# A change to a kernel

A Trainium2 kernel in raw Bass. Each change is traced through the code before it is run; then its result is given, and at the end why.

## The inputs

From the reference program:

~~~python
kernel_name = 'mk_perceiver_d1_seqx_r4_df94c9'
~~~

The reference program's inputs, by name, type and shape:

~~~text
x: float32 [1, 128, 256]
ctx_1024: float32 [1, 12544, 256]
L0_xattn_ln_l_w: float32 [256]
L0_xattn_ln_l_b: float32 [256]
L0_xattn_ln_c_w: float32 [256]
L0_xattn_ln_c_b: float32 [256]
L0_xattn_Wq: float32 [256, 1024]
L0_xattn_Wkv: float32 [256, 2048]
L0_xattn_Wo: float32 [1024, 256]
L0_xattn_bo: float32 [256]
L0_attn_Wq: float32 [256, 256]
L0_attn_bq: float32 [256]
L0_attn_Aq: float32 [8, 256]
L0_attn_Bq: float32 [256, 8]
L0_attn_Wk: float32 [256, 256]
L0_attn_bk: float32 [256]
L0_attn_Ak: float32 [8, 256]
L0_attn_Bk: float32 [256, 8]
L0_attn_Wv: float32 [256, 256]
L0_attn_bv: float32 [256]
L0_attn_Av: float32 [8, 256]
L0_attn_Bv: float32 [256, 8]
L0_attn_Wo: float32 [256, 256]
L0_attn_bo: float32 [256]
L0_attn_Ao: float32 [8, 256]
L0_attn_Bo: float32 [256, 8]
L0_ffn_weight: float8_e4m3fn [256, 256]
L0_ffn_weight_scale: float32 []
L0_ffn_bias: float32 [256]
~~~

## The kernel

This version passes the check below. Parts that the changes do not touch are left out, as marked.

~~~python
from contextlib import ExitStack
import numpy as np
import concourse.bass as bass
from concourse import mybir
ALU = mybir.AluOpType
ACT = mybir.ActivationFunctionType
AX_X = mybir.AxisListType.X
F32 = mybir.dt.float32
F32R = mybir.dt.float32r
BF16 = mybir.dt.bfloat16
U8 = mybir.dt.uint8
U16 = mybir.dt.uint16
I32 = mybir.dt.int32
FP16 = mybir.dt.float16
P = 128
EPS = 1e-5
FP8_MAX = 448.0
LORA_SCALE = 2.0
def perceiver_layer(
    nc, x, ctx, ln_l_w, ln_l_b, ln_c_w, ln_c_b, Wq, Wkv, Wo, bo,
    aWq, abq, aAq, aBq, aWk, abk, aAk, aBk, aWv, abv, aAv, aBv, aWo, abo, aAo, aBo,
    f_weight, f_scale, f_bias, out,
):
    _, N, D = x.shape
    S = ctx.shape[1]
    INNER = Wq.shape[1]
    H = 16
    DH = INNER // H
    KD = D // P
    MI = INNER // P
    TILES = S // P
    PAIRS = TILES // 2
    PASSES = 2
    HP = H // PASSES
    CH = 2
    CW = HP * P // CH
    HC = HP // CH
    ALL = PASSES * TILES
    SCALE = DH ** -0.5
    EXP_LO, EXP_HI = (float(np.float32(np.exp(np.float64(s)))) for s in (-11.0, 11.0))
    AH = 16
    AD = D // AH
    R = aAq.shape[0]
    HT = P // AD
    VW = DH + 1
    HB = 512 // VW
    assert N == P and S == TILES * P and TILES == 2 * PAIRS and D == 2 * P
    with ExitStack() as stack:
        def sb(name, shape, dt=F32):
            return stack.enter_context(nc.sbuf_tensor(name, shape, dt))
        def sem(name):
            return stack.enter_context(nc.semaphore(name))
        bank = [stack.enter_context(nc.psum_tensor(f"bank{n}", [P, 512], F32)) for n in range(8)]
# ... lines 54 to 59 left out
        ones_row = ones[0:1, 0:P]
# ... lines 61 to 63 left out
        head_mask = sb("head_mask", [P, HT])
# ... lines 65 to 86 left out
        cT_lo = [sb(f"cT_lo{b}", [P, KD, P], F32R) for b in range(2)]
        ex = [sb(f"ex{c}", [P, CW]) for c in range(CH)]
        p_hi = [[sb(f"p_hi{b}{c}", [P, CW], F32R) for c in range(CH)] for b in range(2)]
        p_lo = [[sb(f"p_lo{b}{c}", [P, CW], F32R) for c in range(CH)] for b in range(2)]
        sums = sb("sums", [P, KD, H * P])
        foldT = sb("foldT", [P, KD, D])
        neg_w_last = sb("neg_w_last", [P, 1])
        av = sb("av", [P, AH, AD + 1])
        recip = sb("recip", [P, H])
        a_max = sb("a_max", [P, AH])
        a_recip = sb("a_recip", [P, AH])
        amax = sb("amax", [P, 1])
        f_xs = sb("f_xs", [P, 1])
        f_inv = sb("f_inv", [P, 1])
        f_row_scale = sb("f_row_scale", [P, 1])
        f_ws = sb("f_ws", [P, 1])
        f_q = sb("f_q", [P, D], BF16)
        f_qT = sb("f_qT", [P, KD, P], BF16)
        f_bytes = sb("f_bytes", [P, KD, D], U8)
        f_w = sb("f_w", [P, KD, D], BF16)
        f_wT = sb("f_wT", [P, KD, D], BF16)
        abq_col, abk_col = sb("abq_col", [P, KD]), sb("abk_col", [P, KD])
        flat = cT_all[:, :, :, :].rearrange("p t k q -> p (t k q)")
        end = [TILES * D]
        used = [0]
        def from_end(n):
            end[0] -= n
            return flat[:, end[0]:end[0] + n]
        def from_start(n, rows=P):
            used[0] += n
            return flat[0:rows, used[0] - n:used[0]]
        wq = from_end(KD * INNER).rearrange("p (k n) -> p k n", k=KD)
        wk = from_end(KD * INNER).rearrange("p (k n) -> p k n", k=KD)
        qTbd = from_end(MI * 2 * P).rearrange("p (m a q) -> p m a q", m=MI, a=2)
        wkT = from_end(MI * D).rearrange("p (m d) -> p m d", m=MI)
        PROLOGUE_TILE = end[0] // D
        att = wk[:, 0, :].rearrange("p (h d) -> p h d", h=H)
        attT = wk[:, 1, :].rearrange("p (m q) -> p m q", m=MI)
        akT = wkT.rearrange("p m d -> p (m d)").rearrange("p (k h t) -> p k h t", k=KD, h=HT)
        a_p = wq.rearrange("p k n -> p (k n)").rearrange("p (h t) -> p h t", h=AH)
        a_pT = qTbd.rearrange("p m a q -> p (m a) q")
        wv = from_start(KD * INNER).rearrange("p (k n) -> p k n", k=KD)
        wo = from_start(MI * D).rearrange("p (m n) -> p m n", m=MI)
# ... lines 130 to 134 left out
        abv_row, abo_row = from_start(D, 1), from_start(D, 1)
        f_b = from_start(D)
        LATE_TILE = -(-used[0] // D)
        wvE = from_start(KD * H * VW).rearrange("p (k h v) -> p k h v", k=KD, h=H)
        awE = [from_start(KD * D).rearrange("p (k n) -> p k n", k=KD) for n in range(4)]
        x1, hn, x2, x2b, fn, fv, f_pow, f_magic, f_sum, y = (
            sb(n, [P, D]) for n in ("x1", "hn", "x2", "x2b", "fn", "fv", "f_pow", "f_magic", "f_sum", "y"))
        hT, aqT, aoT = (sb(n, [P, KD, P]) for n in ("hT", "aqT", "aoT"))
# ... lines 143 to 152 left out
        s_const = sem("pool_constants_ready")
# ... lines 154 to 191 left out
        s_heads = sem("head_outputs_computed")
        s_lora = sem("loraA_scaled")
        s_awp = [sem(f"attn_weights_{n}_computed") for n in "qkvo"]
        s_awE = [sem(f"attn_weights_{n}_ready") for n in "qkvo"]
        s_recip = sem("denominators_inverted")
        s_att = sem("head_outputs_normalised")
        s_attTp = sem("head_outputs_transposed")
        s_attT0 = sem("attT_heads_0_7_ready")
        s_attT1 = sem("attT_heads_8_15_ready")
        s_xattn = sem("cross_attention_computed")
        s_hn = sem("h_normalised")
        s_hTp = sem("h_transposed")
        s_hT = sem("hT_ready")
        s_aqkp = sem("self_qk_computed")
        s_avp = sem("self_v_computed")
        s_aqT = sem("self_qT_ready")
        s_akT = sem("self_kT_ready")
        s_av = sem("self_v_ready")
        s_ascore = sem("self_scores_computed")
        s_amax = sem("self_max_ready")
        s_ashift = sem("self_scores_shifted")
        s_aexp = sem("self_exp_ready")
        s_apTp = sem("self_probs_transposed")
        s_apT_even = sem("self_probsT_even_banks_ready")
        s_apT_odd = sem("self_probsT_odd_banks_ready")
        s_apv = sem("self_outputs_computed")
        s_ao = sem("self_outputs_normalised")
        s_aoTp = sem("self_outputs_transposed")
        s_aoT = sem("self_outputsT_ready")
        s_attn = sem("self_attention_computed")
        s_fw = sem("fp8_weights_decoded")
        s_fwTp = sem("fp8_weights_transposed")
        s_fwT = sem("fp8_weightsT_ready")
        s_fq = sem("fp8_rows_rounded")
# ... lines 226 to 230 left out
        LATE = 16 * (3 + 4 * 3 + 4 + 3)
        COLS = 16 * 4
        def col(v):
            return v.rearrange("(k p) -> p k", p=P)
        def row(v):
            return v.rearrange("(a d) -> a d", a=1)
        def rows(w):
            return w.rearrange("(k p) n -> p k n", p=P)
        x_rows = x.rearrange("a n d -> (a n) d")
        out_rows = out.rearrange("a n d -> (a n) d")
        ctx_rows = ctx.rearrange("a s d -> (a s) d")
        wkv = rows(Wkv)
        block = stack.enter_context(nc.Block())
        UNROLL = 4
        LOOPED = (PAIRS - 1 - 2) // UNROLL * UNROLL
        def passes(eng, pair):
            for p in range(PASSES):
                pair(p, 0)
                with eng.Fori(1, 1 + LOOPED, UNROLL) as i:
                    for u in range(UNROLL):
                        pair(p, i + u)
                for i in range(1 + LOOPED, PAIRS):
                    pair(p, i)
        @block.sync
        def _(sp):
            sp.dma_start(x_sb[:, :], x_rows).then_inc(s_x, 16)
            sp.dma_start(wk[:, :, :], wkv[:, :, 0:INNER]).then_inc(s_wk, 16)
            for b in range(2):
                sp.dma_start(x_tile[b][:, :], ctx_rows[b * P:(b + 1) * P, :]).then_inc(s_tile[b], 16)
            sp.dma_start(wq[:, :, :], rows(Wq)).then_inc(s_wq, 16)
            def load(p, i):
                for b in range(2):
                    sp.wait_ge(s_z, 2 * (p * PAIRS + i) + b - 1)
                    sp.dma_start(x_tile[b][:, :], ctx_rows[bass.ds((2 * i + b) * P, P), :]).then_inc(s_tile[b], 16)
            def late(dst, src):
                sp.dma_start(dst, src, allow_slow_non_contiguous=True).then_inc(s_late, 16)
            scale_all = bass.AP(f_scale.tensor, 0, [[0, P], [1, 1]])
            bias_all = bass.AP(f_bias.tensor, 0, [[0, P], [1, D]])
            late_loads = [(wv, wkv[:, :, INNER:2 * INNER]), (wo, rows(Wo)), (bo_row, row(bo))]
            for n, (w, a, b_) in enumerate(((aWq, aAq, aBq), (aWk, aAk, aBk), (aWv, aAv, aBv), (aWo, aAo, aBo))):
                late_loads += [(aw[n], rows(w)), (aa[n], a), (abT[n], b_.rearrange("d r -> r d"))]
            late_loads += [(abq_col[:, :], col(abq)), (abk_col[:, :], col(abk)), (abv_row, row(abv)),
                           (abo_row, row(abo)), (f_bytes[:, :, :], rows(f_weight.bitcast(U8))),
                           (f_ws[:, :], scale_all), (f_b, bias_all)]
            assert 16 * len(late_loads) == LATE
            with sp.Fori(1, PAIRS) as i:
                load(0, i)
            FREE = LATE_TILE // 2 + 1
            load(1, 0)
            with sp.Fori(1, FREE + 1) as i:
                load(1, i)
            sp.wait_ge(s_cTsplit, TILES + LATE_TILE)
            at = 0
            for i in range(FREE + 1, FREE + 1 + 7):
                load(1, i)
                for dst, src in late_loads[at:at + 4]:
                    late(dst, src)
                at += 4
            assert at >= len(late_loads)
            with sp.Fori(FREE + 8, PAIRS) as i:
                load(1, i)
            sp.wait_ge(s_out, 16)
        @block.gpsimd
        def _(pool):
            steps = [0]
            def const_step(ins):
                steps[0] += 1
                ins.then_inc(s_pstep, 1)
                pool.wait_ge(s_pstep, steps[0])
            const_step(pool.memset(ident[:, :], 0.0))
            pool.affine_select(out=ident[:, :], in_=ident[:, :], compare_op=ALU.not_equal, fill=1.0, base=0,
                               pattern=[[-1, P]], channel_multiplier=1).then_inc(s_const, 1)
            pool.memset(neg_half[:, :], -0.5).then_inc(s_const, 1)
            pool.memset(qTbd[:, :, :, :], 0.0).then_inc(s_const, 1)
            def inv_sqrt(n):
                pool.wait_ge(s_var, n)
                pool.tensor_tensor(rstd[:, :], veps[:, :], neg_half[:, :], ALU.pow).then_inc(s_rstd, 1)
            def ctx_rstd(g, b):
                pool.wait_ge(s_cvar, g + 1)
                pool.tensor_tensor(c_rstd[b][:, :], c_veps[b][:, :], neg_half[:, :], ALU.pow).then_inc(s_crstd, 1)
            const_step(pool.memset(ones[:, :], 1.0))
            inv_sqrt(1)
            inv_sqrt(2)
            for b in range(2):
                const_step(pool.memset(z_hi[b][:, D - 1:D].bitcast(F32), 1.0))
                const_step(pool.memset(z_lo[b][:, D - 1:D].bitcast(F32), 0.0))
            const_step(pool.memset(last_row[:, :], 0.0))
            pool.affine_select(out=last_row[:, :], in_=last_row[:, :], compare_op=ALU.not_equal, fill=1.0,
                               base=-(P - 1), pattern=[[0, 1]], channel_multiplier=1).then_inc(s_const, 1)
            const_step(pool.memset(head_mask[:, :], 1.0))
            const_step(pool.affine_select(out=head_mask[:, :], in_=head_mask[:, :], compare_op=ALU.is_ge, fill=0.0,
                                          base=0, pattern=[[-AD, HT]], channel_multiplier=1))
            pool.affine_select(out=head_mask[:, :], in_=head_mask[:, :], compare_op=ALU.is_ge, fill=0.0,
                               base=AD - 1, pattern=[[AD, HT]], channel_multiplier=-1).then_inc(s_const, 1)
            pool.memset(av[:, :, AD:AD + 1], 1.0).then_inc(s_const, 1)
            pool.memset(foldT[:, 0, P:D], 0.0).then_inc(s_const, 1)
            def split_z(g, b, first=False):
                pool.wait_ge(s_z, g + 1)
                if not first:
                    pool.wait_ge(s_pv, CH * (g - 1))
                pool.tensor_tensor(z_hi[b][:, 0:D - 1], z[b][:, 0:D - 1], ones[:, 0:D - 1], ALU.mult).then_inc(s_zhi, 1)
                pool.wait_ge(s_zhi, g + 1)
                pool.tensor_tensor(z_lo[b][:, 0:D - 1], z[b][:, 0:D - 1], z_hi[b][:, 0:D - 1].bitcast(F32),
                                   ALU.subtract).then_inc(s_zsplit, 1)
            for g in range(3):
                ctx_rstd(g, g % 2)
            split_z(0, 0, first=True)
            def pair(p, i):
                for b in range(2):
                    g = 2 * (p * PAIRS + i) + b
                    last = p == PASSES - 1 and isinstance(i, int)
                    if not (last and g + 1 >= ALL):
                        split_z(g + 1, 1 - b, first=(p == 0 and isinstance(i, int) and g == 0))
                    if not (last and g + 3 >= ALL):
                        ctx_rstd(g + 3, 1 - b)
            passes(pool, pair)
            for n in range(2):
                inv_sqrt(3 + n)
        @block.tensor
        def _(pe):
            def mm3(dst, hi, lo, mhi, mlo, start, stop):
                pe.matmul(dst, hi, mhi, start=start, stop=False)
                pe.matmul(dst, hi, mlo, start=False, stop=False)
                return pe.matmul(dst, lo, mhi, start=False, stop=stop)
            def transpose_z(g, b, first=False):
                pe.wait_ge(s_z, g + 1)
                if not first:
                    pe.wait_ge(s_cT, g - 1)
                for k in range(KD):
                    ins = pe.transpose(tr_bank[b][:, k * P:(k + 1) * P], z[b][:, k * P:(k + 1) * P], ident[:, :])
                ins.then_inc(s_tr, 1)
            def scores(p, g, b, c, first=False):
                pe.wait_ge(s_cTsplit, g + 1)
                if not first:
                    pe.wait_ge(s_exp, CH * (g - 1) + c + 1)
                cols = slice(p * HP * P + c * CW, p * HP * P + (c + 1) * CW)
                for k in range(KD):
                    ins = mm3(sc_bank[c][:, :], cT_hi[b][:, k, :], cT_lo[b][:, k, :], qk_hi[:, k, cols],
                              qk_lo[:, k, cols], k == 0, k == KD - 1)
                ins.then_inc(s_scores, 1)
            def weighted_sum(g, b, c, start, stop, saved=0):
                pe.wait_ge(s_psplit, CH * g + c + 1)
                if c == 0:
                    pe.wait_ge(s_zsplit, g + 1)
                if saved:
                    pe.wait_ge(s_save[c], saved)
                for k in range(KD):
                    ks = slice(k * P, (k + 1) * P)
                    ins = mm3(acc[k][c][:, :], z_hi[b][:, ks], z_lo[b][:, ks], p_hi[b][c][:, :], p_lo[b][c][:, :],
                              start, stop)
                ins.then_inc(s_pv, 1)
            pe.wait_ge(s_const, 1)
            pe.wait_ge(s_wk, 16)
            for m in range(MI):
# ... lines 385 to 419 left out
            def pair(p, i):
                for b in range(2):
# ... lines 422 to 427 left out
                    for c in range(CH):
                        if c == 0 and p == 0 and not (static and i == PAIRS - 1):
                            transpose_z(g + 2, b)
                        if not (ended and g + 1 >= ALL):
                            scores(next_p, g + 1, 1 - b, c)
                        weighted_sum(g, b, c, first, last, saved=p * KD if first else 0)
            passes(pe, pair)
            pe.wait_ge(s_late, LATE)
# ... lines 436 to 438 left out
            for n in range(4):
                half, kd = n // 2, n % 2
                for k in range(KD):
                    ins = pe.matmul(bank[4 + n][:, :], foldT[:, k, kd * P:(kd + 1) * P],
                                    wv[:, k, half * 512:(half + 1) * 512], start=(k == 0), stop=(k == KD - 1))
                ins.then_inc(s_wvp, 1)
            for c in range(CH):
# ... lines 446 to 450 left out
                o = bank[h // HB][:, (h % HB) * VW:(h % HB + 1) * VW]
                for k in range(KD):
                    ins = pe.matmul(o, sums[:, k, h * P:(h + 1) * P], wvE[:, k, h, :], start=(k == 0),
                                    stop=(k == KD - 1))
                if h % HB == HB - 1 or h == H - 1:
                    ins.then_inc(s_heads, 1)
            def effective_weights(n):
                for k in range(KD):
                    for m in range(KD):
                        dst = bank[4 + n][:, k * D + m * P:k * D + (m + 1) * P]
                        pe.matmul(dst, aw[n][:, m, k * P:(k + 1) * P], ident[:, :], start=True, stop=False,
                                  is_transpose=True)
                        ins = pe.matmul(dst, aa[n][:, k * P:(k + 1) * P], abT[n][:, m * P:(m + 1) * P],
                                        start=False, stop=True)
                ins.then_inc(s_awp[n], 1)
            pe.wait_ge(s_lora, 1)
            effective_weights(2)
            pe.wait_ge(s_att, 3)
            for m in range(MI):
                ins = pe.transpose(bank[4 + m // 4][:, (m % 4) * P:(m % 4 + 1) * P],
                                   att[:, :, :].rearrange("p h d -> p (h d)")[:, m * P:(m + 1) * P], ident[:, :])
                if m % 4 == 3:
                    ins.then_inc(s_attTp, 1)
            effective_weights(3)
            pe.wait_ge(s_attT0, 1)
            pe.wait_ge(s_attT1, 1)
            for m in range(MI):
                pe.matmul(bank[0][:, 0:D], attT[:, m, :], wo[:, m, :], start=(m == 0), stop=False)
            pe.matmul(bank[0][:, 0:D], ones_row[:, :], bo_row[:, :], start=False, stop=True).then_inc(s_xattn, 1)
            effective_weights(0)
            effective_weights(1)
            pe.wait_ge(s_hn, 1)
            for k in range(KD):
                ins = pe.transpose(bank[1][:, k * P:(k + 1) * P], hn[:, k * P:(k + 1) * P], ident[:, :])
            ins.then_inc(s_hTp, 1)
            pe.wait_ge(s_hT, 1)
            for n in range(2):
                pe.wait_ge(s_awE[n], 1)
                for m in range(KD):
                    for k in range(KD):
                        ins = pe.matmul(bank[2 + n][:, m * P:(m + 1) * P], awE[n][:, k, m * P:(m + 1) * P],
                                        hT[:, k, :], start=(k == 0), stop=(k == KD - 1))
                ins.then_inc(s_aqkp, 1)
            pe.wait_ge(s_awE[2], 1)
            for k in range(KD):
                pe.matmul(bank[1][:, 0:D], hT[:, k, :], awE[2][:, k, :], start=(k == 0), stop=False)
            pe.matmul(bank[1][:, 0:D], ones_row[:, :], abv_row[:, :], start=False, stop=True).then_inc(s_avp, 1)
            pe.wait_ge(s_aqT, 1)
            for n in range(4):
                m, half = n // 2, n % 2
                pe.wait_ge(s_akT, m + 1)
                pe.matmul(bank[4 + n][:, :], aqT[:, m, :],
                          akT[:, m, 4 * half:4 * half + 4, :].rearrange("p h t -> p (h t)"),
                          start=True, stop=True).then_inc(s_ascore, 1)
            pe.wait_ge(s_av, 1)
            for n in range(4):
                pe.wait_ge(s_aexp, n + 1)
                for j in range(4):
                    ins = pe.transpose(bank[n][:, j * P:(j + 1) * P], a_p[:, 4 * n + j, :], ident[:, :])
                ins.then_inc(s_apTp, 1)
            for h in range(AH):
                if h % 4 == 0:
                    pe.wait_ge(s_apT_odd if h // 4 % 2 else s_apT_even, h // 8 + 1)
                ins = pe.matmul(bank[4][:, h * (AD + 1):(h + 1) * (AD + 1)], a_pT[:, h, :], av[:, h, :],
                                start=True, stop=True)
            ins.then_inc(s_apv, 1)
            pe.wait_ge(s_ao, 1)
            for k in range(KD):
                ins = pe.transpose(bank[5][:, k * P:(k + 1) * P],
                                   ao[:, :, :].rearrange("p h d -> p (h d)")[:, k * P:(k + 1) * P], ident[:, :])
            ins.then_inc(s_aoTp, 1)
            pe.wait_ge(s_aoT, 1)
            pe.wait_ge(s_awE[3], 1)
            for k in range(KD):
                pe.matmul(bank[6][:, 0:D], aoT[:, k, :], awE[3][:, k, :], start=(k == 0), stop=False)
            pe.matmul(bank[6][:, 0:D], ones_row[:, :], abo_row[:, :], start=False, stop=True).then_inc(s_attn, 1)
            pe.wait_ge(s_fw, 1)
            fw_bank = bank[7][:, :].bitcast(BF16)
# ... lines 529 to 544 left out
        def _(act):
            for dst, src in ((lat_w, ln_l_w), (lat_b, ln_l_b), (ctx_w, ln_c_w), (ctx_b, ln_c_b)):
                act.dma_start(dst[:, :], col(src), allow_slow_non_contiguous=True).then_inc(s_cols, 16)
            act.wait_ge(s_const, 2)
            act.activation(warm[:, :], neg_half[:, :], ACT.Exp)
            def store_cT(b, i):
                for k in range(KD):
                    ins = act.activation(cT_all[:, bass.ds(2 * i + b, 1), k, :],
                                         tr_bank[b][:, k * P:(k + 1) * P].unsqueeze(1), ACT.Identity,
                                         bias=ctx_b[:, k:k + 1], scale=ctx_w[:, k:k + 1])
                ins.then_inc(s_cT, 1)
            def exps(g, c, first=False, transposed=None):
                if transposed is not None:
                    act.wait_ge(s_tr, transposed)
                act.wait_ge(s_scores, CH * g + c + 1)
                if not first:
                    act.wait_ge(s_psplit, CH * (g - 1) + c + 1)
                act.activation(ex[c][:, :], sc_bank[c][:, :], ACT.Exp, scale=SCALE).then_inc(s_exp, 1)
            act.wait_ge(s_cols, COLS)
            act.wait_ge(s_latTp, 1)
            for k in range(KD):
                act.activation(latT[:, k, :], bank[4][:, k * P:(k + 1) * P], ACT.Identity, bias=lat_b[:, k:k + 1],
                               scale=lat_w[:, k:k + 1]).then_inc(s_latT, 1)
            for n in range(0, 4, 2):
                act.wait_ge(s_wkTp, n + 1)
                if n:
                    act.wait_ge(s_wkT, n)
                act.copy(wkT[:, 2 * n:2 * n + 2, :], bank[n][:, :].rearrange("p (m d) -> p m d", m=2))\
                   .then_inc(s_wkT, 1)
            act.wait_ge(s_const, 3)
            for n in range(2):
                act.wait_ge(s_qTp, n + 1)
# ... lines 577 to 581 left out
            for n in range(8):
                mm, k = n // KD, n % KD
                act.wait_ge(s_qkp, n + 1)
                act.copy(qk_hi[:, k, mm * 512:(mm + 1) * 512], bank[n % 4][:, :]).then_inc(s_qkhi, 1)
            exps(0, 0, first=True)
            exps(0, 1, first=True)
            def pair(p, i):
                for b in range(2):
# ... lines 590 to 593 left out
                    if not (ended and g + 1 >= ALL):
                        exps(g + 1, 0, transposed=g + 3 if store else None)
                    if store:
                        store_cT(b, i + 1)
                    if static and i == PAIRS - 1 and b == 1:
                        act.wait_ge(s_pv, CH * g + 1)
                        for k in range(KD):
                            act.copy(sums[:, k, p * HP * P:p * HP * P + CW], acc[k][0][:, :]).then_inc(s_save[0], 1)
                    if not (ended and g + 1 >= ALL):
                        exps(g + 1, 1)
            passes(act, pair)
            for n in range(4):
                half, kd = n // 2, n % 2
                act.wait_ge(s_wvp, n + 1)
                act.copy(wvE[:, kd, 8 * half:8 * half + 8, 0:DH],
                         bank[4 + n][:, :].rearrange("p (h d) -> p h d", h=8)).then_inc(s_wvE, 1)
            def effective_weights(n):
                act.wait_ge(s_awp[n], 1)
                act.copy(awE[n][:, :, :], bank[4 + n][:, :].rearrange("p (k d) -> p k d", k=KD)).then_inc(s_awE[n], 1)
            effective_weights(2)
            act.wait_ge(s_attTp, 1)
            act.copy(attT[:, 0:4, :], bank[4][:, :].rearrange("p (m q) -> p m q", m=4)).then_inc(s_attT0, 1)
            effective_weights(3)
            effective_weights(0)
            effective_weights(1)
            act.wait_ge(s_hTp, 1)
            act.copy(hT[:, :, :], bank[1][:, 0:D].rearrange("p (k q) -> p k q", k=KD)).then_inc(s_hT, 1)
            act.wait_ge(s_late, LATE)
            act.wait_ge(s_aqkp, 1)
            for m in range(KD):
                ins = act.activation(aqT[:, m, :], bank[2][:, m * P:(m + 1) * P], ACT.Identity,
                                     bias=abq_col[:, m:m + 1], scale=1.0)
            ins.then_inc(s_aqT, 1)
            act.wait_ge(s_avp, 1)
            act.wait_ge(s_const, 6)
            act.copy(av[:, :, 0:AD], bank[1][:, 0:D].rearrange("p (h d) -> p h d", h=AH)).then_inc(s_av, 1)
            for n in range(4):
                act.wait_ge(s_ashift, n + 1)
                act.activation(a_p[:, 4 * n:4 * n + 4, :], a_p[:, 4 * n:4 * n + 4, :], ACT.Exp,
                               scale=AD ** -0.5).then_inc(s_aexp, 1)
            for n in range(0, 4, 2):
                act.wait_ge(s_apTp, n + 1)
                act.copy(a_pT[:, 4 * n:4 * n + 4, :], bank[n][:, :].rearrange("p (h t) -> p h t", h=4))\
                   .then_inc(s_apT_even, 1)
            act.wait_ge(s_aoTp, 1)
            act.copy(aoT[:, :, :], bank[5][:, 0:D].rearrange("p (k q) -> p k q", k=KD)).then_inc(s_aoT, 1)
            act.wait_ge(s_fwTp, 1)
            act.copy(f_wT[:, :, :], bank[7][:, 0:D].bitcast(BF16).rearrange("p (k d) -> p k d", k=KD)).then_inc(s_fwT, 1)
            act.wait_ge(s_fqTp, 1)
            act.copy(f_qT[:, :, :], bank[0][:, 0:P].bitcast(BF16).rearrange("p (k q) -> p k q", k=KD)).then_inc(s_fqT, 1)
            act.wait_ge(s_y, 1)
            act.dma_start(out_rows, y[:, :]).then_inc(s_out, 16)
        @block.vector
        def _(dve):
            count = [0]
            def link(ins):
                count[0] += 1
                ins.then_inc(s_dstep, 1)
                dve.wait_ge(s_dstep, count[0])
            nvar = [0]
            def normalise(dst, src):
                nvar[0] += 1
                link(dve.bn_stats(stats[:, :], src[:, :]))
                link(dve.bn_aggr(mv[:, :], stats[:, :]))
                dve.tensor_scalar(veps[:, :], mv[:, 1:2], EPS, None, ALU.add).then_inc(s_var, 1)
                dve.wait_ge(s_rstd, nvar[0])
                return dve.tensor_scalar(dst[:, :], src[:, :], mv[:, 0:1], rstd[:, 0:1], ALU.subtract, ALU.mult)
            dve.wait_ge(s_x, 16)
            link(normalise(xn, x_sb))
            normalise(lat, xn).then_inc(s_latn, 1)
            def tile_stats(tiles_of_b, b):
                dve.wait_ge(s_tile[b], 16 * tiles_of_b)
                dve.bn_stats(c_stats[b][:, :], x_tile[b][:, :]).then_inc(s_cst, 1)
            def tile_aggr(g, b, waited=False):
                if not waited:
                    dve.wait_ge(s_cst, g + 1)
                dve.bn_aggr(c_mv[b][:, :], c_stats[b][:, :]).then_inc(s_cag, 1)
            def tile_veps(g, b):
                dve.wait_ge(s_cag, g + 1)
                dve.tensor_scalar(c_veps[b][:, :], c_mv[b][:, 1:2], EPS, None, ALU.add).then_inc(s_cvar, 1)
            def tile_z(g, b, first=False, transposed=None):
                dve.wait_ge(s_crstd, g + 1)
                if not first:
                    if transposed is not None:
                        dve.wait_ge(s_tr, transposed)
                    dve.wait_ge(s_zsplit, g - 1)
                dve.tensor_scalar(z[b][:, :], x_tile[b][:, :], c_mv[b][:, 0:1], c_rstd[b][:, 0:1], ALU.subtract,
                                  ALU.mult).then_inc(s_z, 1)
            def split_cT_hi(p, g, b, i, first=False):
                if not first:
                    dve.wait_ge(s_scores, CH * (g - 1))
                if p == 0:
                    dve.wait_ge(s_cT, g + 1)
                dve.tensor_scalar(cT_hi[b][:, :, :].unsqueeze(1), cT_all[:, bass.ds(2 * i + b, 1), :, :], 1.0, None,
                                  ALU.mult).then_inc(s_cth, 1)
            def split_cT_lo(g, b, i):
                dve.wait_ge(s_cth, g + 1)
                dve.tensor_tensor(cT_lo[b][:, :, :].unsqueeze(1), cT_all[:, bass.ds(2 * i + b, 1), :, :],
                                  cT_hi[b][:, :, :].unsqueeze(1).bitcast(F32), ALU.subtract).then_inc(s_cTsplit, 1)
            def clip_hi(g, b, c, first=False, stats_of=None):
                dve.wait_ge(s_exp, CH * g + c + 1)
                if not first:
                    dve.wait_ge(s_pv, CH * (g - 2) + c + 1)
                dve.tensor_scalar(p_hi[b][c][:, :], ex[c][:, :], EXP_LO, EXP_HI, ALU.max, ALU.min).then_inc(s_phi, 1)
                if stats_of is not None:
                    dve.wait_ge(s_cst, stats_of + 1)
                dve.tensor_scalar(ex[c][:, :], ex[c][:, :], EXP_LO, EXP_HI, ALU.max, ALU.min).then_inc(s_clip, 1)
            def split_p_lo(g, b, c):
                dve.wait_ge(s_phi, CH * g + c + 1)
                dve.wait_ge(s_clip, CH * g + c + 1)
                dve.tensor_tensor(p_lo[b][c][:, :], ex[c][:, :], p_hi[b][c][:, :].bitcast(F32), ALU.subtract)\
                   .then_inc(s_psplit, 1)
# ... lines 706 to 714 left out
            for g in range(2):
                tile_z(g, g, first=True)
            dve.wait_ge(s_const, 7)
            dve.wait_ge(s_cols, COLS)
            dve.tensor_copy(identb[:, :], ident[:, :])
# ... lines 720 to 725 left out
            ins.then_inc(s_foldT, 1)
            dve.wait_ge(s_const, 3)
            for n in range(2):
                dve.wait_ge(s_qTp, n + 1)
# ... lines 730 to 749 left out
            def pair(p, i):
                for b in range(2):
# ... lines 752 to 766 left out
                    if more3:
                        tile_aggr(g + 3, 1 - b, waited=True)
                    if more1:
                        split_p_lo(g + 1, 1 - b, 0)
# ... lines 771 to 781 left out
            def save_chunk1(p):
                dve.wait_ge(s_pv, CH * TILES * (p + 1))
                for k in range(KD):
                    dve.tensor_copy(sums[:, k, p * HP * P + CW:(p + 1) * HP * P], acc[k][1][:, :])\
                       .then_inc(s_save[1], 1)
            passes(dve, pair)
            dve.memset(wvE[:, 0, :, DH:VW], 0.0)
            dve.tensor_copy(wvE[:, 1, :, DH:VW], last_row[:, 0:1].unsqueeze(1).to_broadcast([P, H, 1])).then_inc(s_wvden, 1)
            save_chunk1(PASSES - 1)
            def fp8_weights():
                link(dve.tensor_copy(f_u[:, :, :], f_bytes[:, :, :]))
                dve.tensor_scalar(f_mag[:, :, :], f_u[:, :, :], 0x7F, 7, ALU.bitwise_and, ALU.logical_shift_left)
                link(dve.tensor_scalar(f_sgn[:, :, :], f_u[:, :, :], 0x80, 8, ALU.bitwise_and, ALU.logical_shift_left))
                link(dve.tensor_tensor(f_h[:, :, :], f_mag[:, :, :], f_sgn[:, :, :], ALU.bitwise_or))
                dve.tensor_scalar(f_w[:, :, :], f_h[:, :, :].bitcast(FP16), 256.0, None, ALU.mult).then_inc(s_fw, 1)
            def per_head(t, n, w):
                return t.unsqueeze(2).to_broadcast([P, n, w])
            dve.wait_ge(s_late, LATE)
            dve.tensor_scalar(aa_all, aa_all, LORA_SCALE, None, ALU.mult).then_inc(s_lora, 1)
            fp8_weights()
            banks_of = [range(j, min(j + HB, H)) for j in range(0, H, HB)]
            for j, hs in enumerate(banks_of):
                o = bank[j][:, 0:len(hs) * VW].rearrange("p (h v) -> p h v", v=VW)
                dve.wait_ge(s_heads, j + 1)
                dve.reciprocal(recip[:, hs[0]:hs[-1] + 1].unsqueeze(2), o[:, :, DH:VW]).then_inc(s_recip, 1)
                dve.wait_ge(s_recip, j + 1)
                dve.tensor_tensor(att[:, hs[0]:hs[-1] + 1, :], o[:, :, 0:DH],
                                  per_head(recip[:, hs[0]:hs[-1] + 1], len(hs), DH), ALU.mult).then_inc(s_att, 1)
            dve.wait_ge(s_attTp, 2)
            dve.tensor_copy(attT[:, 4:8, :], bank[5][:, :].rearrange("p (m q) -> p m q", m=4)).then_inc(s_attT1, 1)
            dve.wait_ge(s_xattn, 1)
            link(dve.tensor_tensor(x1[:, :], x_sb[:, :], bank[0][:, 0:D], ALU.add))
            normalise(hn, x1).then_inc(s_hn, 1)
            dve.wait_ge(s_aqkp, 2)
            for m in range(KD):
                dve.scalar_tensor_tensor(akT[:, m, :, :],
                                         bank[3][:, m * P:(m + 1) * P].unsqueeze(1).to_broadcast([P, HT, P]),
                                         abk_col[:, m:m + 1], per_head(head_mask[:, :], HT, P),
                                         ALU.add, ALU.mult).then_inc(s_akT, 1)
            for n in range(4):
                s_view = bank[4 + n][:, :].rearrange("p (h t) -> p h t", h=4)
                dve.wait_ge(s_ascore, n + 1)
                dve.tensor_reduce(a_max[:, 4 * n:4 * n + 4], s_view, AX_X, ALU.max).then_inc(s_amax, 1)
                dve.wait_ge(s_amax, n + 1)
                dve.tensor_tensor(a_p[:, 4 * n:4 * n + 4, :], s_view, per_head(a_max[:, 4 * n:4 * n + 4], 4, P),
                                  ALU.subtract).then_inc(s_ashift, 1)
            for n in range(1, 4, 2):
                dve.wait_ge(s_apTp, n + 1)
                dve.tensor_copy(a_pT[:, 4 * n:4 * n + 4, :], bank[n][:, :].rearrange("p (h t) -> p h t", h=4))\
                   .then_inc(s_apT_odd, 1)
            dve.wait_ge(s_apv, 1)
            o = bank[4][:, 0:AH * (AD + 1)].rearrange("p (h v) -> p h v", v=AD + 1)
            link(dve.reciprocal(a_recip[:, :].unsqueeze(2), o[:, :, AD:AD + 1]))
            dve.tensor_tensor(ao[:, :, :], o[:, :, 0:AD], per_head(a_recip[:, :], AH, AD), ALU.mult).then_inc(s_ao, 1)
            dve.wait_ge(s_attn, 1)
            link(dve.tensor_tensor(x2[:, :], x1[:, :], bank[6][:, 0:D], ALU.add))
            link(normalise(fn, x2))
            link(dve.tensor_reduce(amax[:, :], fn[:, :], AX_X, ALU.max, apply_absolute_value=True))
            link(dve.tensor_scalar(f_xs[:, :], amax[:, :], 1e-12, 1.0 / FP8_MAX, ALU.max, ALU.mult))
            link(dve.reciprocal(f_inv[:, :], f_xs[:, :]))
            link(dve.tensor_scalar(fv[:, :], fn[:, :], f_inv[:, 0:1], None, ALU.mult))
            link(dve.tensor_scalar(f_pow[:, :].bitcast(I32), fv[:, :].bitcast(I32), 0x7F800000, None, ALU.bitwise_and))
            link(dve.tensor_scalar(f_magic[:, :], f_pow[:, :], 2.0 ** -6, 1.5 * 2.0 ** 20, ALU.max, ALU.mult))
            link(dve.tensor_tensor(f_sum[:, :], fv[:, :], f_magic[:, :], ALU.add))
            dve.tensor_tensor(f_q[:, :], f_sum[:, :], f_magic[:, :], ALU.subtract).then_inc(s_fq, 1)
            dve.tensor_tensor(f_row_scale[:, :], f_xs[:, :], f_ws[:, :], ALU.mult)
            link(dve.tensor_tensor(x2b[:, :], x2[:, :], f_b[:, :], ALU.add))
            dve.wait_ge(s_ffn, 1)
            dve.scalar_tensor_tensor(y[:, :], bank[1][:, 0:D], f_row_scale[:, 0:1], x2b[:, :], ALU.mult, ALU.add)\
               .then_inc(s_y, 1)
_INS = ['x', 'ctx_1024', 'L0_xattn_ln_l_w', 'L0_xattn_ln_l_b', 'L0_xattn_ln_c_w', 'L0_xattn_ln_c_b', 'L0_xattn_Wq',
# ... lines 853 to 856 left out
_OUTS = [((1, 128, 256), 'float32')]
def kernel(**inputs):
    import concourse.bacc as _bacc
    from concourse.bass_utils import run_bass_kernel_spmd as _run
    nc = _bacc.Bacc("TRN2", target_bir_lowering=False, num_devices=1)
    arrays, args = {}, []
    for name in _INS:
        a = np.ascontiguousarray(inputs[name])
        arrays[f"in_{name}_dram"] = a
        args.append(nc.dram_tensor(f"in_{name}_dram", a.shape, mybir.dt.from_np(a.dtype), kind="ExternalInput").ap())
    for i, (shape, dtype) in enumerate(_OUTS):
        dt = mybir.dt.from_np(np.dtype(dtype))
        args.append(nc.dram_tensor(f"out_{i}_dram", shape, dt, kind="ExternalOutput").ap())
# ... lines 870 to 873 left out
~~~

## The check

Each version is built for the chip and then run in the instruction-level simulator with its race detector on. The run must end, and the outputs must be finite and agree with the reference within bounds. A version can fail by a data race, a semaphore race, a deadlock, NaN or inf, wrong values, a read of memory that it has not written, or a refusal by the build. The simulator fills memory that was never written with NaN and refuses most reads of bytes that still belong to an earlier tile.

## Change 1, to the kernel above

~~~diff
--- before.py
+++ after.py
@@ -93,6 +93,7 @@
         neg_w_last = sb("neg_w_last", [P, 1])
         av = sb("av", [P, AH, AD + 1])
         recip = sb("recip", [P, H])
+        a_k1 = sb("a_k1", [P, P])
         a_max = sb("a_max", [P, AH])
         a_recip = sb("a_recip", [P, AH])
         amax = sb("amax", [P, 1])
@@ -202,18 +203,20 @@
         s_hn = sem("h_normalised")
         s_hTp = sem("h_transposed")
         s_hT = sem("hT_ready")
-        s_aqkp = sem("self_qk_computed")
+        s_akp = sem("self_k_computed")
+        s_aqp = sem("self_q_computed")
+        s_ak1 = sem("self_kT_heads_8_15_with_bias")
         s_avp = sem("self_v_computed")
         s_aqT = sem("self_qT_ready")
-        s_akT = sem("self_kT_ready")
+        s_akT = [sem(f"self_kT_half{m}_ready") for m in range(KD)]
         s_av = sem("self_v_ready")
         s_ascore = sem("self_scores_computed")
         s_amax = sem("self_max_ready")
         s_ashift = sem("self_scores_shifted")
         s_aexp = sem("self_exp_ready")
         s_apTp = sem("self_probs_transposed")
-        s_apT_even = sem("self_probsT_even_banks_ready")
-        s_apT_odd = sem("self_probsT_odd_banks_ready")
+        s_apT = sem("self_probsT_banks_0_1_3_ready")
+        s_apT2 = sem("self_probsT_bank_2_ready")
         s_apv = sem("self_outputs_computed")
         s_ao = sem("self_outputs_normalised")
         s_aoTp = sem("self_outputs_transposed")
@@ -241,6 +244,7 @@
         ctx_rows = ctx.rearrange("a s d -> (a s) d")
         wkv = rows(Wkv)
         block = stack.enter_context(nc.Block())
+        AW_BANK = (4, 5, 3, 3)
         UNROLL = 4
         LOOPED = (PAIRS - 1 - 2) // UNROLL * UNROLL
         def passes(eng, pair):
@@ -344,8 +348,12 @@
                     if not (last and g + 3 >= ALL):
                         ctx_rstd(g + 3, 1 - b)
             passes(pool, pair)
-            for n in range(2):
-                inv_sqrt(3 + n)
+            inv_sqrt(3)
+            pool.wait_ge(s_ak1, 1)
+            pool.wait_ge(s_const, 6)
+            pool.tensor_tensor(akT[:, 1, :, :], a_k1[:, :].unsqueeze(1).to_broadcast([P, HT, P]),
+                               head_mask[:, :].unsqueeze(2).to_broadcast([P, HT, P]), ALU.mult).then_inc(s_akT[1], 1)
+            inv_sqrt(4)
         @block.tensor
         def _(pe):
             def mm3(dst, hi, lo, mhi, mlo, start, stop):
@@ -457,63 +465,72 @@
             def effective_weights(n):
                 for k in range(KD):
                     for m in range(KD):
-                        dst = bank[4 + n][:, k * D + m * P:k * D + (m + 1) * P]
+                        dst = bank[AW_BANK[n]][:, k * D + m * P:k * D + (m + 1) * P]
                         pe.matmul(dst, aw[n][:, m, k * P:(k + 1) * P], ident[:, :], start=True, stop=False,
                                   is_transpose=True)
                         ins = pe.matmul(dst, aa[n][:, k * P:(k + 1) * P], abT[n][:, m * P:(m + 1) * P],
                                         start=False, stop=True)
                 ins.then_inc(s_awp[n], 1)
-            pe.wait_ge(s_lora, 1)
-            effective_weights(2)
-            pe.wait_ge(s_att, 3)
             for m in range(MI):
+                if m in (0, MI - 1):
+                    pe.wait_ge(s_att, 2 if m == 0 else 3)
                 ins = pe.transpose(bank[4 + m // 4][:, (m % 4) * P:(m % 4 + 1) * P],
                                    att[:, :, :].rearrange("p h d -> p (h d)")[:, m * P:(m + 1) * P], ident[:, :])
                 if m % 4 == 3:
                     ins.then_inc(s_attTp, 1)
-            effective_weights(3)
-            pe.wait_ge(s_attT0, 1)
-            pe.wait_ge(s_attT1, 1)
             for m in range(MI):
+                if m == 0:
+                    pe.wait_ge(s_attT0, 1)
+                if m == MI // 2:
+                    pe.wait_ge(s_attT1, 1)
                 pe.matmul(bank[0][:, 0:D], attT[:, m, :], wo[:, m, :], start=(m == 0), stop=False)
             pe.matmul(bank[0][:, 0:D], ones_row[:, :], bo_row[:, :], start=False, stop=True).then_inc(s_xattn, 1)
+            pe.wait_ge(s_lora, 1)
+            effective_weights(1)
             effective_weights(0)
-            effective_weights(1)
             pe.wait_ge(s_hn, 1)
             for k in range(KD):
                 ins = pe.transpose(bank[1][:, k * P:(k + 1) * P], hn[:, k * P:(k + 1) * P], ident[:, :])
             ins.then_inc(s_hTp, 1)
             pe.wait_ge(s_hT, 1)
-            for n in range(2):
+            for n, done in ((1, s_akp), (0, s_aqp)):
                 pe.wait_ge(s_awE[n], 1)
                 for m in range(KD):
                     for k in range(KD):
                         ins = pe.matmul(bank[2 + n][:, m * P:(m + 1) * P], awE[n][:, k, m * P:(m + 1) * P],
                                         hT[:, k, :], start=(k == 0), stop=(k == KD - 1))
-                ins.then_inc(s_aqkp, 1)
-            pe.wait_ge(s_awE[2], 1)
-            for k in range(KD):
-                pe.matmul(bank[1][:, 0:D], hT[:, k, :], awE[2][:, k, :], start=(k == 0), stop=False)
-            pe.matmul(bank[1][:, 0:D], ones_row[:, :], abv_row[:, :], start=False, stop=True).then_inc(s_avp, 1)
+                ins.then_inc(done, 1)
             pe.wait_ge(s_aqT, 1)
             for n in range(4):
                 m, half = n // 2, n % 2
-                pe.wait_ge(s_akT, m + 1)
+                if half == 0:
+                    pe.wait_ge(s_akT[m], 1)
                 pe.matmul(bank[4 + n][:, :], aqT[:, m, :],
                           akT[:, m, 4 * half:4 * half + 4, :].rearrange("p h t -> p (h t)"),
                           start=True, stop=True).then_inc(s_ascore, 1)
-            pe.wait_ge(s_av, 1)
-            for n in range(4):
+            effective_weights(2)
+            def transposed_probs(n):
                 pe.wait_ge(s_aexp, n + 1)
                 for j in range(4):
                     ins = pe.transpose(bank[n][:, j * P:(j + 1) * P], a_p[:, 4 * n + j, :], ident[:, :])
                 ins.then_inc(s_apTp, 1)
+            transposed_probs(0)
+            transposed_probs(1)
+            pe.wait_ge(s_awE[2], 1)
+            pe.wait_ge(s_ashift, 2)
+            for k in range(KD):
+                pe.matmul(bank[5][:, 0:D], hT[:, k, :], awE[2][:, k, :], start=(k == 0), stop=False)
+            pe.matmul(bank[5][:, 0:D], ones_row[:, :], abv_row[:, :], start=False, stop=True).then_inc(s_avp, 1)
+            transposed_probs(2)
+            transposed_probs(3)
+            pe.wait_ge(s_av, 1)
             for h in range(AH):
                 if h % 4 == 0:
-                    pe.wait_ge(s_apT_odd if h // 4 % 2 else s_apT_even, h // 8 + 1)
+                    pe.wait_ge(*((s_apT, 1), (s_apT, 2), (s_apT2, 1), (s_apT, 3))[h // 4])
                 ins = pe.matmul(bank[4][:, h * (AD + 1):(h + 1) * (AD + 1)], a_pT[:, h, :], av[:, h, :],
                                 start=True, stop=True)
             ins.then_inc(s_apv, 1)
+            effective_weights(3)
             pe.wait_ge(s_ao, 1)
             for k in range(KD):
                 ins = pe.transpose(bank[5][:, k * P:(k + 1) * P],
@@ -609,34 +626,36 @@
                          bank[4 + n][:, :].rearrange("p (h d) -> p h d", h=8)).then_inc(s_wvE, 1)
             def effective_weights(n):
                 act.wait_ge(s_awp[n], 1)
-                act.copy(awE[n][:, :, :], bank[4 + n][:, :].rearrange("p (k d) -> p k d", k=KD)).then_inc(s_awE[n], 1)
-            effective_weights(2)
+                act.copy(awE[n][:, :, :], bank[AW_BANK[n]][:, :].rearrange("p (k d) -> p k d", k=KD))\
+                   .then_inc(s_awE[n], 1)
+            def self_exp(n):
+                act.wait_ge(s_ashift, n + 1)
+                act.activation(a_p[:, 4 * n:4 * n + 4, :], a_p[:, 4 * n:4 * n + 4, :], ACT.Exp,
+                               scale=AD ** -0.5).then_inc(s_aexp, 1)
             act.wait_ge(s_attTp, 1)
             act.copy(attT[:, 0:4, :], bank[4][:, :].rearrange("p (m q) -> p m q", m=4)).then_inc(s_attT0, 1)
-            effective_weights(3)
+            effective_weights(1)
             effective_weights(0)
-            effective_weights(1)
-            act.wait_ge(s_hTp, 1)
-            act.copy(hT[:, :, :], bank[1][:, 0:D].rearrange("p (k q) -> p k q", k=KD)).then_inc(s_hT, 1)
             act.wait_ge(s_late, LATE)
-            act.wait_ge(s_aqkp, 1)
+            act.wait_ge(s_akp, 1)
+            act.activation(a_k1[:, :], bank[3][:, P:2 * P], ACT.Identity, bias=abk_col[:, 1:2], scale=1.0)\
+               .then_inc(s_ak1, 1)
+            act.wait_ge(s_aqp, 1)
             for m in range(KD):
                 ins = act.activation(aqT[:, m, :], bank[2][:, m * P:(m + 1) * P], ACT.Identity,
                                      bias=abq_col[:, m:m + 1], scale=1.0)
             ins.then_inc(s_aqT, 1)
+            self_exp(0)
+            self_exp(1)
+            effective_weights(2)
+            self_exp(2)
+            self_exp(3)
             act.wait_ge(s_avp, 1)
             act.wait_ge(s_const, 6)
-            act.copy(av[:, :, 0:AD], bank[1][:, 0:D].rearrange("p (h d) -> p h d", h=AH)).then_inc(s_av, 1)
-            for n in range(4):
-                act.wait_ge(s_ashift, n + 1)
-                act.activation(a_p[:, 4 * n:4 * n + 4, :], a_p[:, 4 * n:4 * n + 4, :], ACT.Exp,
-                               scale=AD ** -0.5).then_inc(s_aexp, 1)
-            for n in range(0, 4, 2):
-                act.wait_ge(s_apTp, n + 1)
-                act.copy(a_pT[:, 4 * n:4 * n + 4, :], bank[n][:, :].rearrange("p (h t) -> p h t", h=4))\
-                   .then_inc(s_apT_even, 1)
-            act.wait_ge(s_aoTp, 1)
-            act.copy(aoT[:, :, :], bank[5][:, 0:D].rearrange("p (k q) -> p k q", k=KD)).then_inc(s_aoT, 1)
+            act.copy(av[:, :, 0:AD], bank[5][:, 0:D].rearrange("p (h d) -> p h d", h=AH)).then_inc(s_av, 1)
+            act.wait_ge(s_apTp, 3)
+            act.copy(a_pT[:, 8:12, :], bank[2][:, :].rearrange("p (h t) -> p h t", h=4)).then_inc(s_apT2, 1)
+            effective_weights(3)
             act.wait_ge(s_fwTp, 1)
             act.copy(f_wT[:, :, :], bank[7][:, 0:D].bitcast(BF16).rearrange("p (k d) -> p k d", k=KD)).then_inc(s_fwT, 1)
             act.wait_ge(s_fqTp, 1)
@@ -812,12 +831,12 @@
             dve.wait_ge(s_xattn, 1)
             link(dve.tensor_tensor(x1[:, :], x_sb[:, :], bank[0][:, 0:D], ALU.add))
             normalise(hn, x1).then_inc(s_hn, 1)
-            dve.wait_ge(s_aqkp, 2)
-            for m in range(KD):
-                dve.scalar_tensor_tensor(akT[:, m, :, :],
-                                         bank[3][:, m * P:(m + 1) * P].unsqueeze(1).to_broadcast([P, HT, P]),
-                                         abk_col[:, m:m + 1], per_head(head_mask[:, :], HT, P),
-                                         ALU.add, ALU.mult).then_inc(s_akT, 1)
+            dve.wait_ge(s_hTp, 1)
+            dve.tensor_copy(hT[:, :, :], bank[1][:, 0:D].rearrange("p (k q) -> p k q", k=KD)).then_inc(s_hT, 1)
+            dve.wait_ge(s_akp, 1)
+            dve.scalar_tensor_tensor(akT[:, 0, :, :], bank[3][:, 0:P].unsqueeze(1).to_broadcast([P, HT, P]),
+                                     abk_col[:, 0:1], per_head(head_mask[:, :], HT, P), ALU.add, ALU.mult)\
+               .then_inc(s_akT[0], 1)
             for n in range(4):
                 s_view = bank[4 + n][:, :].rearrange("p (h t) -> p h t", h=4)
                 dve.wait_ge(s_ascore, n + 1)
@@ -825,14 +844,16 @@
                 dve.wait_ge(s_amax, n + 1)
                 dve.tensor_tensor(a_p[:, 4 * n:4 * n + 4, :], s_view, per_head(a_max[:, 4 * n:4 * n + 4], 4, P),
                                   ALU.subtract).then_inc(s_ashift, 1)
-            for n in range(1, 4, 2):
+            for n in (0, 1, 3):
                 dve.wait_ge(s_apTp, n + 1)
                 dve.tensor_copy(a_pT[:, 4 * n:4 * n + 4, :], bank[n][:, :].rearrange("p (h t) -> p h t", h=4))\
-                   .then_inc(s_apT_odd, 1)
+                   .then_inc(s_apT, 1)
             dve.wait_ge(s_apv, 1)
             o = bank[4][:, 0:AH * (AD + 1)].rearrange("p (h v) -> p h v", v=AD + 1)
             link(dve.reciprocal(a_recip[:, :].unsqueeze(2), o[:, :, AD:AD + 1]))
             dve.tensor_tensor(ao[:, :, :], o[:, :, 0:AD], per_head(a_recip[:, :], AH, AD), ALU.mult).then_inc(s_ao, 1)
+            dve.wait_ge(s_aoTp, 1)
+            dve.tensor_copy(aoT[:, :, :], bank[5][:, 0:D].rearrange("p (k q) -> p k q", k=KD)).then_inc(s_aoT, 1)
             dve.wait_ge(s_attn, 1)
             link(dve.tensor_tensor(x2[:, :], x1[:, :], bank[6][:, 0:D], ALU.add))
             link(normalise(fn, x2))
~~~

### Trace

1. The hunks, in the diff's order.
   - `a_k1 [P,P]` is added: 512 bytes per partition.
   - Semaphores: `s_aqkp` becomes `s_akp` and `s_aqp`, `s_ak1` is new, `s_akT` becomes a list of two, and `s_apT_even/odd` become `s_apT`/`s_apT2`.
   - `AW_BANK = (4, 5, 3, 3)` gives the banks for the effective weights q, k, v, o.
   - Pool: between `inv_sqrt(3)` and `inv_sqrt(4)` it multiplies `a_k1` by `head_mask` into `akT[:, 1]`.
   - PE: attT transposes come first, then the Wo product, weights k and q, projections k then q, scores, weights v, probs 0 and 1, the v product in bank 5, probs 2 and 3, outputs, weights o.
   - ACT: it loses the hT and aoT copies and the even-bank copies, gains `a_k1`, and interleaves the exps.
   - DVE: it gains hT and aoT, keeps only `akT[:, 0]`, and copies prob banks 0, 1 and 3.

2. Sizes: `AH = 16`, `AD = 16`, `HT = 8`, `KD = 2`. From INNER = 1024, `DH = 64`, `VW = 65`, `HB = 7`. Heads occupy banks 0 (0..6), 1 (7..13) and 2 (14, 15), so `s_att` reaches 3. The added space is 512 bytes. The total cannot be formed because lines are left out. The printed names add three semaphores net.

3. May the attT transposes start at `s_att` 2? Value 2 means heads 0..13 are written. Transposes m = 0..6 read heads 2m and 2m+1, at most 13. At m = 7 the wait is 3, covering heads 14 and 15. Banks 4 and 5 last held the wv folds. ACT drains those into `wvE`, and the head products consume `wvE`; the wait for that hand-over is in left-out lines (partly left out).

4. Wo product in bank 0: m = 0..3 wait on `s_attT0` (ACT copies attT 0..3) and m = 4 on `s_attT1` (DVE copies attT 4..7). DVE's reads of bank 0 ended before `s_att` 1. The split waits cover every operand.

5. Weights k and q: `effective_weights(1)` overwrites bank 5, last read by DVE's attT copy, and `s_attT1` was waited on. `effective_weights(0)` overwrites bank 4, read by ACT's attT copy, and `s_attT0` was waited on. `s_lora` precedes both. ACT takes them in the same order, 1 then 0.

6. hT: PE writes bank 1 after `s_hn`, and DVE copies after `s_hTp`. DVE's next wait, `s_akp`, needs only hT and `awE[1]`, so there is no cycle. The k projection goes to bank 3 and q to bank 2. DVE left bank 2 at `s_att` 3, already waited on.

7. New consumers of bank 3. PE completes both 128-column halves, then does `ins.then_inc(done, 1)` with `done = s_akp`. ACT does `act.wait_ge(s_akp, 1)` and reads `bank[3][:, P:2 * P]`. DVE does `dve.wait_ge(s_akp, 1)` and reads `bank[3][:, 0:P]`. Is there an order between these reads? ACT's earlier waits are `s_awp[1]`, `s_awp[0]` and `s_late`; DVE's are `s_xattn`, `s_rstd` and `s_hTp`. Neither engine waits on the other's result: `s_ak1` is awaited by Pool only, and `s_akT[0]` by PE only. Both reads can therefore start on the same increment, and both cover all 128 partitions.

8. Do disjoint columns separate them? Each half is 512 bytes, and both lie in the one 2 KiB bank 3. The Trainium skill's PSUM page states that two different engines on one bank and quadrant collide whichever bytes they touch, ScalarE read against VectorE read included, and that nothing arbitrates. The old code read bank 3 from DVE alone and bank 2 from ACT. The change thus introduces an unordered two-engine access to one bank. Whether the check's detector counts two reads is not shown by the printed lines.

9. The Pool product: both inputs and the output are SBUF, so Pool's lack of a PSUM port is respected. `a_k1` is written by ACT before `s_ak1`. `head_mask` is the fifth `s_const` increment and the wait is 6. The bias `abk_col[:, 1:2]` is covered by `s_late`. The value is (k + bias) * mask, as before. `inv_sqrt(4)` needs the variance of x2, which comes later.

10. Scores: n = 0 waits `s_akT[0]` and n = 2 waits `s_akT[1]`. Banks 4 and 5 were drained by `awE[0]` and `awE[1]`, both waited on. `effective_weights(2)` then writes bank 3. PE has seen `s_akT[0]` (DVE's read done) and `s_akT[1]`, which follows `s_ak1` (ACT's read done). Overwriting is ordered; only the two reads are not ordered with each other.

11. Probs and v, by hand.
    - Prob 0 goes to bank 0, whose x1 read ended before `s_hn`. Prob 1 goes to bank 1, freed by `s_hT`.
    - The v product goes to bank 5 after `s_ashift` 2, so scores 1 have been read.
    - Prob 2 goes to bank 2, freed by `s_aqT`. Prob 3 goes to bank 3, freed by `s_awE[2]`.
    - ACT runs exps 0 and 1, weights v, exps 2 and 3, then waits `s_avp`. PE requires only exps 0 and 1 and `awE[2]` before `s_avp`. No cycle forms.

12. Output products: DVE's `s_apT` values 1, 2, 3 mean banks 0, 1, 3; ACT's `s_apT2` means bank 2. The tuple at h = 0, 4, 8, 12 matches. Bank 4 was read before `s_ashift` 1. ACT fills `av` after `s_const` 6 from bank 5, and `s_av` gates PE.

13. Tail: `effective_weights(3)` reuses bank 3 after `s_apT` 3, DVE's last read there. aoT transposes reuse bank 5 after `s_av`. Bank 6 is free because `s_aexp` 4 implies `s_ashift` 4. DVE's aoT copy precedes its `s_attn` wait, and ACT's weights o precede its fp8 copies. No stall arises.

14. Weighing: values, waits and bank reuse agree everywhere except steps 7 and 8. There ACT and DVE read bank 3 off the same `s_akp` with nothing between them, which the chip treats as a bank collision. It is the only fault found. The doubt is whether the detector applies bank granularity to two reads. The forecast is a PSUM bank conflict at bank 3, with a pass if only conflicts involving a write are reported.

Verdict before the run: it fails with a data race (chance of passing: 46 in 100).

### Result

The version failed with a data race.

~~~text
PsumBankConflict: PSUM bank conflict (core 0): Activation READ(bank3) and the earlier DVE READ(bank3) both use PSUM bank 3, partitions 0-31, and nothing orders them: the earlier instruction is DVE instruction #2405 and engine Activation is only synchronized with DVE instructions through #2404.
Prior Instruction I-4609 : DVE TensorScalarPtr wait:S[self_k_computed]>=1 out=[dt.float32@cT_all_set+16896:[[25088, 128], [1, 1024]]] in=[dt.float32@bank3_set:[[512, 128], [0, 8], [1, 128]], dt.float32@abk_col_set:[[2, 128], [1, 1]], dt.float32@head_mask_set:[[8, 128], [1, 8], [0, 128]]] op0=AluOpType.add reverse0=False op1=AluOpType.mult reverse1=False apply_transpose=False is_tensor_scalar_addr=False is_scalar_tensor_tensor=True is_tensor_tensor_scan=False negate_second_output=False  update:S[self_kT_half0_ready]++1
Current Instruction I-2982 : ACT Activation wait:S[self_k_computed]>=1 out=[dt.float32@a_k1_set:[[128, 128], [1, 128]]] in=[dt.float32@bank3_set+128:[[512, 128], [1, 128]], dt.float32@abk_col_set+1:[[2, 128], [1, 1]], 1, 0] func=ActivationFunctionType.Identity  update:S[self_kT_heads_8_15_with_bias]++1
~~~

## Trying a fix

Steps 7 and 8 found this: the Activation read at `bank3_set+128` and the DVE read at `bank3_set` both wait only for `self_k_computed`. Activation is synchronized through DVE #2404, so #2405 is missing; its own update, `self_kT_half0_ready`, can order the reads.

~~~diff
--- before.py
+++ after.py
@@ -639,4 +639,5 @@
             act.wait_ge(s_late, LATE)
             act.wait_ge(s_akp, 1)
+            act.wait_ge(s_akT[0], 1)
             act.activation(a_k1[:, :], bank[3][:, P:2 * P], ACT.Identity, bias=abk_col[:, 1:2], scale=1.0)\
                .then_inc(s_ak1, 1)
~~~

`s_akT[0]` rises when DVE has finished its bank 3 read, so ACT's read of the other half starts after it. DVE needs only `s_akp` by then, and ACT has already delivered `awE[1]` and `awE[0]`; no cycle forms. The other printed bank hand-overs pass through PE or a direct wait. The remaining risk is a second fault hidden by this one, such as a bank 6 or 7 hand-over in left-out lines. Chance of passing: 88 in 100.

The patched version passed the check.

The run confirms that ACT's wait on `s_akT[0]` orders the two bank 3 reads and that no second fault appears in the check; the patched version was not run on a chip. The patch cures the fault. It gives up the overlap of ACT's `a_k1` read with DVE's product, and `aqT` queues behind it. A DVE wait on `s_ak1` would order them too; no run tested that. The forecast's risk at banks 6 and 7 rested on left-out lines.

## Why change 1 failed

The deciding rule, in the message and on the Trainium skill's PSUM page: two engines may not use one bank and the same partitions unordered, even for two reads of disjoint columns. In the kernel before the change, DVE alone read the k projection in bank 3, and ACT read the q projection in bank 2.

Results on a chip can be wrong when the reads overlap: the skill page measured ScalarE-read against VectorE-read raising PSUM_COLLISION, with wrong data for the readers.

The trace in hindsight. Steps 7 and 8 decided it, and both hold. Step 1 is wrong in one detail: it says that ACT loses the even-bank copies, but ACT loses only the bank 0 copy and keeps the bank 2 copy, as step 12 says. The result settles step 8's doubt and step 14's "if only conflicts involving a write are reported": this detector reports two reads. The patched version's pass also fits steps 10 to 13, which found no second fault. Step 3 rested on left-out lines for the release of banks 4 and 5, and step 2 left the space total unformed.

To carry over. When a change hands part of a PSUM bank's readout to a second engine, check that the two reads are ordered or lie in different banks or quadrants; disjoint columns do not separate them.
